# A change to a kernel

A Trainium2 kernel in Tile for eight cores. Each change is traced through the code before it is run; then its result is given, and at the end why.

## The inputs

From the reference program:

~~~python
kernel_name = 'mk_xattn_ffn_d1_seqx_r4_1e1269'
~~~

The reference program's inputs, by name, type and shape, before any split over the cores:

~~~text
x: bfloat16 [4, 512, 512]
ctx_512: bfloat16 [4, 512, 128]
L0_xattn_W0: bfloat16 [8, 128, 64]
L0_xattn_a_self0: bfloat16 [8, 64]
L0_xattn_a_neigh0: bfloat16 [8, 64]
L0_xattn_b0: bfloat16 [8, 64]
L0_xattn_W1: bfloat16 [8, 512, 64]
L0_xattn_a_self1: bfloat16 [8, 64]
L0_xattn_a_neigh1: bfloat16 [8, 64]
L0_xattn_b1: bfloat16 [8, 64]
L0_ffn_gate_up_proj: bfloat16 [4, 512, 1024]
L0_ffn_down_proj: bfloat16 [4, 512, 512]
~~~

## The kernel

This version passes the check below.

~~~python
from concourse import bass, mybir
from concourse.libnrt import (
    TRN2_NUM_CORES_PER_NODE,
    PhysicalAddress,
    get_dma_mask_from_physical,
    logical_to_physical_core_id,
)
from concourse.masks import make_identity
BF = mybir.dt.bfloat16
F32 = mybir.dt.float32
ALU = mybir.AluOpType
ACTF = mybir.ActivationFunctionType
ENG = mybir.EngineType
H = 8
O = 64
MASKV = -10000000000.0
def input_shard_spec():
    pair = ("core_a", "core_b")
    return {"x": (pair, "hbm", None), "ctx_512": (pair, None, None)}
def _route(arm, dst_rank):
    logical = arm.logical
    target = logical - logical % 8 + dst_rank
    phys = logical_to_physical_core_id(target, arm.node_id_4, trn_type="TRN2")
    mask = get_dma_mask_from_physical(arm.pa.phys, phys)
    return PhysicalAddress.from_phys(phys), mask
def kernel(tc, ins, outs):
    nc = tc.nc
    PE, ACT, DVE, POOL, SP = nc.tensor, nc.scalar, nc.vector, nc.gpsimd, nc.sync
    ins = {k: v[tuple(slice(None) for _ in v.shape)] for k, v in ins.items()}
    x, ctx, out = ins["x"], ins["ctx_512"], outs[0]
    out = out[tuple(slice(None) for _ in out.shape)]
    with (
        tc.sbuf_pool(name="const", bufs=1) as cp,
        tc.sbuf_pool(name="work", bufs=2) as wp,
        tc.psum_pool(name="big", bufs=4) as pb,
        tc.psum_pool(name="tp", bufs=2) as pt,
        tc.psum_pool(name="acc", bufs=2) as pa,
    ):
        hT = cp.tile([128, 2, 4, 128], BF, name="hT")
        hTm = cp.tile([128, 2, 4, 128], BF, name="hTm")
        gath = cp.tile([128, 8, 2, 512], BF, name="gath")
        with tc.collective(
            replica_groups=[list(range(8))], shared_outs=[hTm[:], gath[:]], sems=5
        ) as cc, tc.manual_schedule(
            engines={ENG.PE, ENG.Activation, ENG.DVE, ENG.Pool}
        ):
            ident = cp.tile([128, 128], BF, name="ident")
            make_identity(nc, ident[:])
            W0 = cp.tile([128, H, O], BF, name="W0")
            ACT.dma_start(W0[:], ins["L0_xattn_W0"].rearrange("h f o -> f h o"))
            hf = SP.snap(SP.partition_id() % 2)
            own, oth = hf * 256, 256 - hf * 256
            ctx_sb = cp.tile([128, 4, 128], BF, name="ctx_sb")
            for k, off in ((0, own), (1, oth)):
                SP.dma_start(
                    ctx_sb[64 * k : 64 * k + 64, :, :],
                    ctx[0, bass.ds(off, 256), :].rearrange("(g q) f -> g q f", q=4),
                )
            a_nat = [cp.tile([16, 2, O], BF, name="a_nat%d" % l) for l in range(2)]
            def load_a(l):
                for k, nm in enumerate(("a_self", "a_neigh")):
                    POOL.dma_start(a_nat[l][8 * k : 8 * k + 8, 0, :], ins["L0_xattn_%s%d" % (nm, l)])
            load_a(0)
            xm = cp.tile([128, 2, 2, 256], BF, name="xm")
            x_nat = cp.tile([128, 2, 512], BF, name="x_nat")
            xv = x[0].rearrange("(g b e) c -> e g b c", b=2, e=2)
            for k, off in ((0, own), (1, oth)):
                SP.dma_start(xm[:, :, k, :], xv[:, :, :, bass.ds(off, 256)])
            warm = cp.tile([128, 1], F32, name="warm")
            ACT.activation(warm[:], nc.const_aps.tensor(0.0, [128, 1], F32), ACTF.Exp)
            brow = cp.tile([128, 2, 512], BF, name="brow")
            DVE.memset(brow[:], 0.0)
            for l in range(2):
                SP.dma_start(
                    brow[0:1, l, :], ins["L0_xattn_b%d" % l].rearrange("h o -> (h o)").unsqueeze(0)
                )
            W1 = cp.tile([128, 4, H, O], BF, name="W1")
            for kc in range(4):
                SP.dma_start(
                    W1[:, kc],
                    ins["L0_xattn_W1"][:, 128 * kc : 128 * kc + 128, :].rearrange("h f o -> f h o"),
                )
            for e2 in range(2):
                SP.dma_start(x_nat[64 * e2 : 64 * e2 + 64, :, :], xv[e2])
            Wgu = cp.tile([128, 4, 4, 1024], BF, name="Wgu")
            Wd = cp.tile([128, 4, 4, 512], BF, name="Wd")
            for e in range(4):
                SP.dma_start(
                    Wgu[:, e], ins["L0_ffn_gate_up_proj"][e].rearrange("(k p) d -> p k d", p=128)
                )
                SP.dma_start(
                    Wd[:, e], ins["L0_ffn_down_proj"][e].rearrange("(k p) d -> p k d", p=128)
                )
            wa0 = cp.tile([128, 128], BF, name="wa0")
            POOL.memset(wa0[:], 0.0)
            pm = cp.tile([128, 4], F32, name="pm")
            POOL.memset(pm[:], 0.0)
            for lo, c, val in ((32, 0, 0.2), (0, 1, 1.0), (0, 2, 0.2), (32, 3, 1.0)):
                POOL.memset(pm[lo : lo + 8, c : c + 1], val)
            amask = cp.tile([128, 4, 2, 8], BF, name="amask")
            POOL.memset(amask[:], 0.0)
            for h2 in range(2):
                for c in range(4):
                    POOL.memset(amask[64 * h2 : 64 * h2 + 64, c, :, 2 * c + h2], 1.0)
            mhalf = cp.tile([128, 2], F32, name="mhalf")
            POOL.memset(mhalf[:], -0.5)
            feat = [cp.tile([128, 4, H, O + 1], BF, name="feat%d" % l) for l in range(2)]
            POOL.memset(feat[0][:, :, :, O : O + 1], 1.0)
            load_a(1)
            wa1 = cp.tile([128, 4, 128], BF, name="wa1")
            POOL.memset(wa1[:], 0.0)
            POOL.memset(feat[1][:, :, :, O : O + 1], 1.0)
            dmask = cp.tile([128, 8], BF, name="dmask")
            DVE.tensor_tensor(dmask[:], ident[:, 0:8], ident[:, 32:40], op=ALU.add)
            first = ident[:, 0:1].to_broadcast([128, 128])
            def wt(W, evac):
                WT_ps = pt.tile([128, 4, 128], BF, name="WT_ps", tag="tp")
                for c in range(4):
                    PE.transpose(
                        WT_ps[:, c, :], W[:, 2 * c : 2 * c + 2, :].rearrange("p h o -> p (h o)"), ident[:]
                    )
                WT = wp.tile([128, 4, 128], BF, name="WT")
                evac(WT[:], WT_ps[:])
                return WT
            def times_a(WT, l, wa, evac):
                wa_ps = pt.tile([128, 16], F32, name="wa_ps", tag="tp")
                for c in range(4):
                    PE.matmul(wa_ps[:], WT[:, c, :], A[l][:, c, :], start=c == 0, stop=c == 3)
                evac(
                    wa[:, 0:64].rearrange("p (s k) -> p s k", s=2)[:, :, 0:8],
                    wa_ps[:].rearrange("p (s k) -> p s k", s=2),
                )
            def rstd_of(mv, name):
                rstd = cp.tile([128, 1], F32, name=name + "_rstd")
                ve = cp.tile([128, 1], F32, name=name + "_ve")
                DVE.tensor_scalar(ve[:], mv[:, 1:2], 1e-5, None, op0=ALU.add)
                POOL.tensor_tensor(rstd[:], ve[:], mhalf[:, 0:1], op=ALU.pow)
                return rstd
            M = cp.tile([128, 2, 512], F32, name="M")
            def mask_stats(b):
                st = wp.tile([128, 6], F32, name="ln1_st")
                mv = wp.tile([128, 2], F32, name="ln1_mv")
                DVE.bn_stats(st[:], xm[:, b].rearrange("p k c -> p (k c)"))
                DVE.bn_aggr(mv[:], st[:])
                return mv, rstd_of(mv, "ln1_%d" % b)
            def mask(b, mv, rstd, eng):
                ma = wp.tile([128, 1], F32, name="ma")
                mb = wp.tile([128, 1], F32, name="mb")
                DVE.tensor_scalar(ma[:], rstd[:], -MASKV, None, op0=ALU.mult)
                DVE.scalar_tensor_tensor(mb[:], mv[:, 0:1], -1.0, ma[:], op0=ALU.mult, op1=ALU.mult)
                DVE.tensor_scalar(mb[:], mb[:], MASKV, None, op0=ALU.add)
                for k in range(2):
                    eng.tensor_scalar(
                        M[:, b, 256 * k : 256 * k + 256].rearrange("p (q g) -> p g q", q=4),
                        xm[:, b, k, :].rearrange("p (g q) -> p g q", q=4),
                        ma[:], mb[:], op0=ALU.mult, op1=ALU.add,
                    )
            def project(l, jc, pieces, pool=pt, tag="tp"):
                f_ps = pool.tile([128, 512], F32, name="f_ps", tag=tag)
                for k, (wgt, mv) in enumerate(pieces):
                    PE.matmul(f_ps[:], wgt, mv, start=k == 0, stop=False)
                PE.matmul(f_ps[:], first, brow[:, l, :], start=False, stop=True)
                ACT.copy(feat[l][:, jc, :, 0:O], f_ps[:].rearrange("p (h o) -> p h o", h=H))
            rhs = [cp.tile([128, 512], BF, name="rhs%d" % l) for l in range(2)]
            lhs = [cp.tile([128, 2, H, 128], BF, name="lhs%d" % l) for l in range(2)]
            sb = [cp.tile([128, 2, 128], BF, name="sb%d" % l) for l in range(2)]
            def make_rhs(l, c0, r_ps, eng=DVE):
                n = r_ps.shape[-1]
                dst = rhs[l][:, c0 : c0 + n]
                if eng is ACT:
                    ACT.activation(dst, r_ps, ACTF.Identity, bias=pm[:, 1:2], scale=pm[:, 0:1])
                else:
                    DVE.tensor_scalar(dst, r_ps, pm[:, 0:1], pm[:, 1:2], op0=ALU.mult, op1=ALU.add)
            def make_sb(l, b, r_ps, eng=DVE):
                if eng is ACT:
                    ACT.activation(
                        sb[l][:, b, :], r_ps, ACTF.Identity, bias=pm[:, 3:4], scale=pm[:, 2:3]
                    )
                else:
                    DVE.tensor_scalar(
                        sb[l][:, b, :], r_ps, pm[:, 2:3], pm[:, 3:4], op0=ALU.mult, op1=ALU.add
                    )
            def make_lhs(l, b, h0, h1, eng):
                eng.tensor_tensor(
                    lhs[l][:, b, h0:h1, :],
                    sb[l][:, b, :].unsqueeze(1).to_broadcast([128, h1 - h0, 128]),
                    dmask[:, h0:h1].unsqueeze(2).to_broadcast([128, h1 - h0, 128]),
                    op=ALU.mult,
                )
            class Attention:
                def __init__(self, l, out):
                    self.l, self.out = l, out
                    self.zt, self.Rt, self.pt_, self.ot = {}, {}, {}, {}
                    self.pTs, self.pTp, self.vx = {}, {}, {}
                def z(self, i, k):
                    b, hp = divmod(i, 4)
                    z_ps = self.zt[i, k] = pb.tile([128, 512], F32, name="z_ps", tag="big")
                    PE.matmul(
                        z_ps[:], lhs[self.l][:, b, 2 * hp + k, :], rhs[self.l][:], start=True, stop=True
                    )
                def relu(self, i, k):
                    R = self.Rt[i, k] = wp.tile([128, 512], BF, name="R", bufs=4)
                    ACT.activation(R[:], self.zt[i, k][:], ACTF.Relu, scale=4.0)
                def add(self, i, k):
                    PE.matmul(
                        self.zt[i, k][:], ident[:], self.Rt[i, k][:],
                        start=False, stop=True, skip_group_check=True,
                    )
                def soft(self, i, k):
                    ne = wp.tile([128, 512], F32, name="ne", bufs=4)
                    nm = wp.tile([128, 1], F32, name="nm", bufs=6)
                    DVE.tensor_tensor_reduce(
                        ne[:], self.zt[i, k][:], M[:, i // 4, :], scale=-1.0, scalar=3.0e38,
                        op0=ALU.add, op1=ALU.min, accum_out=nm[:],
                    )
                    p = self.pt_[i, k] = wp.tile([128, 512], BF, name="p", bufs=4)
                    ACT.activation(p[:], ne[:], ACTF.Exp, bias=nm[:], scale=-1.0)
                def trans(self, i, k):
                    if k == 0:
                        self.pTp[i] = pt.tile([128, 2, 4, 128], BF, name="pT_ps", tag="tp")
                        self.pTs[i] = wp.tile([128, 2, 4, 128], BF, name="pT", bufs=2)
                    for jc in range(4):
                        PE.transpose(
                            self.pTp[i][:, k, jc, :], self.pt_[i, k][:, 128 * jc : 128 * jc + 128], ident[:]
                        )
                def evac(self, i, ks=slice(0, 2)):
                    DVE.tensor_copy(self.pTs[i][:, ks], self.pTp[i][:, ks])
                def mul(self, i, k):
                    if k == 0 and (i >= 6 or i % 2 == 0):
                        o_ps = pa.tile([128, 4, O + 1], F32, name="o_ps", tag="acc")
                        self.ot[i] = o_ps[:, 0:2]
                        if i < 6:
                            self.ot[i, "pair"] = o_ps
                            self.ot[i + 1] = o_ps[:, 2:4]
                    pT = self.pTs[i, k] if i == 7 else self.pTs[i][:, k]
                    for jc in range(4):
                        PE.matmul(
                            self.ot[i][:, k, :], pT[:, jc, :],
                            feat[self.l][:, jc, 2 * (i % 4) + k, :], start=jc == 0, stop=jc == 3,
                        )
                def norm(self, i, n):
                    o = self.ot[i, "pair"] if n == 2 else self.ot[i]
                    rinv = wp.tile([128, 4], F32, name="rinv")[:, 0 : 2 * n]
                    v = wp.tile([128, 4, O], F32, name="v")[:, 0 : 2 * n]
                    ex = wp.tile([128, 4, O], F32, name="ex")[:, 0 : 2 * n]
                    DVE.reciprocal(rinv, o[:, :, O])
                    DVE.tensor_tensor(
                        v, o[:, :, 0:O], rinv.unsqueeze(2).to_broadcast([128, 2 * n, O]), op=ALU.mult
                    )
                    self.vx[i] = (v, ex)
                def expo(self, i):
                    v, ex = self.vx[i]
                    ACT.activation(ex, v, ACTF.Exp)
                def elu(self, i, n):
                    v, ex = self.vx[i]
                    self.out(i // 4, slice(2 * (i % 4), 2 * (i % 4) + 2 * n), v, ex)
                def start(self):
                    for k in range(2):
                        self.z(0, k)
                        self.relu(0, k)
                    for k in range(2):
                        self.z(1, k)
                    for k in range(2):
                        self.add(0, k)
                def step(self, i, fill=lambda where: None):
                    ahead = i + 1 < 8
                    if ahead and i > 0:
                        self.relu(i + 1, 0)
                    self.soft(i, 0)
                    fill("a")
                    if ahead:
                        if i == 0:
                            self.relu(i + 1, 0)
                        self.relu(i + 1, 1)
                    self.soft(i, 1)
                    if i >= 1:
                        self.trans(i - 1, 1)
                    if i >= 2:
                        self.mul(i - 2, 0)
                        self.mul(i - 2, 1)
                    if i + 2 < 8:
                        self.z(i + 2, 0)
                    if ahead:
                        self.add(i + 1, 0)
                    if i >= 1:
                        self.evac(i - 1)
                    if i >= 3 and i % 2 == 1:
                        self.norm(i - 3, 2)
                        self.expo(i - 3)
                    if i >= 4 and i % 2 == 0:
                        self.elu(i - 4, 2)
                    fill("b")
                    if i < 7:
                        self.trans(i, 0)
                    if i + 2 < 8:
                        self.z(i + 2, 1)
                    if ahead:
                        self.add(i + 1, 1)
                    fill("c")
                def last(self, fill=lambda: None):
                    self.soft(7, 0)
                    self.soft(7, 1)
                    self.trans(6, 1)
                    self.mul(5, 0)
                    self.mul(5, 1)
                    self.evac(6)
                    fill()
                    for k in range(2):
                        t7 = pt.tile([128, 4, 128], BF, name="pT_ps7", tag="tp")
                        s7 = self.pTs[7, k] = wp.tile([128, 4, 128], BF, name="pT7")
                        for jc in range(4):
                            PE.transpose(
                                t7[:, jc, :], self.pt_[7, k][:, 128 * jc : 128 * jc + 128], ident[:]
                            )
                        if k == 0:
                            DVE.tensor_copy(s7[:], t7[:])
                            self.norm(4, 2)
                            self.mul(6, 0)
                            self.mul(6, 1)
                        else:
                            ACT.copy(s7[:], t7[:])
                    self.mul(7, 0)
                    self.mul(7, 1)
                    self.expo(4)
                def rest(self, fill=lambda: None):
                    self.norm(6, 1)
                    self.expo(6)
                    self.elu(4, 2)
                    self.norm(7, 1)
                    self.expo(7)
                    self.elu(6, 1)
                    fill()
                    self.elu(7, 1)
            zero = cp.tile([128, 512], BF, name="zero")
            DVE.memset(zero[:], 0.0)
            def heat(n, pool=pb, tag="big"):
                h_ps = pool.tile([128, 512], F32, name="h_ps", tag=tag)
                for _ in range(n):
                    PE.matmul(h_ps[:], zero[:, 0:128], zero[:], start=True, stop=True)
            heat(7)
            cT_ps = pt.tile([128, 4, 128], BF, name="cT_ps", tag="tp")
            for q in range(4):
                PE.transpose(cT_ps[:, q, :], ctx_sb[:, q, :], ident[:])
            ctxT = cp.tile([128, 2, 4, 64], BF, name="ctxT")
            DVE.tensor_copy(
                ctxT[:].rearrange("p t q g -> p q t g"),
                cT_ps[:].rearrange("p q (t g) -> p q t g", t=2),
            )
            WT0 = wt(W0, ACT.copy)
            A = [cp.tile([128, 4, 16], BF, name="A%d" % l) for l in range(2)]
            def make_A(l):
                DVE.tensor_copy(a_nat[l][:, 1, :], a_nat[l][:, 0, :])
                aT_ps = pt.tile([128, 16], BF, name="aT_ps", tag="tp")
                PE.transpose(aT_ps[:], a_nat[l][:].rearrange("p d o -> p (d o)"), ident[0:16, 0:16])
                aT = wp.tile([128, 16], BF, name="aT")
                DVE.tensor_copy(aT[:], aT_ps[:])
                DVE.tensor_tensor(
                    A[l][:],
                    amask[:].rearrange("p c s h -> p c (s h)"),
                    aT[:].unsqueeze(1).to_broadcast([128, 4, 16]),
                    op=ALU.mult,
                )
            heat(1)
            make_A(0)
            heat(1)
            cflat = ctxT[:].rearrange("p t q g -> p (t q g)")
            W0f = W0[:].rearrange("p h o -> p (h o)")
            def feat0(jc):
                project(0, jc, [(cflat[:, 128 * jc : 128 * jc + 128], W0f)])
            times_a(WT0, 0, wa0[:], DVE.tensor_copy)
            heat(1)
            rs_ps = pt.tile([128, 256], F32, name="rs_ps", tag="tp")
            PE.matmul(rs_ps[:], wa0[:], cflat[:, 0:256], start=True, stop=True)
            rn_ps = pa.tile([128, 512], F32, name="rn_ps", tag="acc")
            PE.matmul(rn_ps[:], wa0[:], cflat, start=True, stop=True)
            make_sb(0, 0, rs_ps[:, 0:128])
            make_rhs(0, 0, rn_ps[:], ACT)
            make_lhs(0, 0, 0, 2, DVE)
            feat0(0)
            feat0(1)
            mv_0, rstd_0 = mask_stats(0)
            make_lhs(0, 0, 2, 4, DVE)
            make_sb(0, 1, rs_ps[:, 128:256])
            mask(0, mv_0, rstd_0, DVE)
            make_lhs(0, 0, 4, 8, POOL)
            hb = [cp.tile([128, H, O], BF, name="hb%d" % b) for b in range(2)]
            def out0(b, hs, v, ex):
                DVE.tensor_scalar(ex, ex, 1.0, -1.0, op0=ALU.min, op1=ALU.add)
                DVE.tensor_tensor(hb[b][:, hs, :], v, ex, op=ALU.max)
            at0 = Attention(0, out0)
            at0.start()
            hh = (hT, hTm)
            W1f = [W1[:, kc].rearrange("p h o -> p (h o)") for kc in range(4)]
            hTp = {}
            def h_trans(b, kcs):
                if b not in hTp:
                    hTp[b] = pt.tile([128, 4, 128], BF, name="hT_ps", tag="tp")
                hflat = hb[b][:].rearrange("p h o -> p (h o)")
                for kc in kcs:
                    PE.transpose(hTp[b][:, kc, :], hflat[:, 128 * kc : 128 * kc + 128], ident[:])
                if kcs[-1] == 3:
                    DVE.tensor_copy(hT[:, b], hTp[b][:])
            def send_h(b):
                for arm in tc.SwitchCoreId([ENG.Pool], n=4 * TRN2_NUM_CORES_PER_NODE):
                    r = arm.logical % 8
                    to, mask = _route(arm, r ^ 1)
                    cc.remote_dma(
                        hTm[:, b], hT[:, b], remote_sem=cc.sems[b],
                        pid=to.pnc, routing_id=to.rid, dma_engine_mask=mask,
                    )
                cc.wait_inc(cc.sems[b], 16, acquire=[hTm[:, b]])
            def rows1(t, b, eng=DVE):
                r_ps = pb.tile([128, 128], F32, name="r_ps1", tag="big")
                for kc in range(4):
                    PE.matmul(
                        r_ps[:], wa1[:, kc, :], hh[t][:, b, kc, :], start=kc == 0, stop=kc == 3
                    )
                if t == 0:
                    make_sb(1, b, r_ps[:], eng)
                make_rhs(1, 256 * t + 128 * b, r_ps[:], eng)
            def feat1(t, b, **kw):
                project(1, 2 * t + b, [(hh[t][:, b, kc, :], W1f[kc]) for kc in range(4)], **kw)
            WT1 = {}
            def fill0(i):
                def fill(where):
                    if where == "a" and i == 0:
                        feat0(2)
                    if where == "b" and i == 0:
                        feat0(3)
                        mv_1, rstd_1 = mask_stats(1)
                        mask(1, mv_1, rstd_1, POOL)
                        make_lhs(0, 1, 0, 4, POOL)
                        make_lhs(0, 1, 4, 8, POOL)
                    if where == "b" and i == 1:
                        make_A(1)
                    if where == "b" and 3 <= i < 7:
                        times_a(WT1[i - 3], 1, wa1[:, i - 3, :], DVE.tensor_copy)
                    if where == "c" and 2 <= i < 6:
                        WT1[i - 2] = wt(W1[:, i - 2], ACT.copy if i % 2 else DVE.tensor_copy)
                    if where == "c" and i == 6:
                        h_trans(0, (0, 1, 2, 3))
                        send_h(0)
                return fill
            for i in range(7):
                at0.step(i, fill0(i))
            at0.last(lambda: rows1(0, 0, ACT))
            make_lhs(1, 0, 0, 4, POOL)
            make_lhs(1, 0, 4, 8, POOL)
            on_big = dict(pool=pb, tag="big")
            feat1(0, 0, **on_big)
            at0.rest(lambda: h_trans(1, (0, 1, 2)))
            h_trans(1, (3,))
            send_h(1)
            rows1(1, 0, ACT)
            feat1(1, 0, **on_big)
            rows1(0, 1)
            make_lhs(1, 1, 0, 4, POOL)
            make_lhs(1, 1, 4, 8, POOL)
            heat(3)
            rows1(1, 1)
            x2 = cp.tile([128, 2, 512], F32, name="x2")
            xm1 = cp.tile([128, 2, 512], F32, name="xm1")
            obuf = cp.tile([128, 2, 512], BF, name="obuf")
            st2 = [cp.tile([128, n, 6], F32, name="st2_%d" % n) for n in (2, 4)]
            ov = out.rearrange("b (hf g bl e) c -> e bl g (b hf) c", hf=2, bl=2, e=2)
            def out1(b, hs, v, ex):
                cols = slice(64 * hs.start, 64 * hs.stop)
                vf = v.rearrange("p h o -> p (h o)")
                ef = ex.rearrange("p h o -> p (h o)")
                POOL.tensor_tensor(vf, vf, x_nat[:, b, cols], op=ALU.add)
                DVE.scalar_tensor_tensor(ef, ef, 1.0, xm1[:, b, cols], op0=ALU.min, op1=ALU.add)
                DVE.tensor_tensor(x2[:, b, cols], vf, ef, op=ALU.max)
                w = (256, 128)[b]
                for c in range(cols.start, cols.stop, w):
                    DVE.bn_stats(st2[b][:, c // w, :], x2[:, b, c : c + w])
            xT, yp, gu, th, it, mvr = {}, {}, {}, {}, {}, {}
            def ffn_stats(b):
                mv2 = wp.tile([128, 2], F32, name="mv2")
                DVE.bn_aggr(mv2[:], st2[b][:].rearrange("p a s -> p (a s)"))
                mvr[b] = (mv2, rstd_of(mv2, "ln2_%d" % b))
            def ffn_norm(b):
                mv2, rstd2 = mvr[b]
                xn = wp.tile([128, 512], BF, name="xn")
                xT_ps = pt.tile([128, 4, 128], BF, name="xT_ps", tag="tp")
                for half in range(2):
                    cols = slice(256 * half, 256 * half + 256)
                    DVE.tensor_scalar(
                        xn[:, cols], x2[:, b, cols], mv2[:, 0:1], rstd2[:],
                        op0=ALU.subtract, op1=ALU.mult,
                    )
                    for kc in (2 * half, 2 * half + 1):
                        PE.transpose(xT_ps[:, kc, :], xn[:, 128 * kc : 128 * kc + 128], ident[:])
                xT[b] = wp.tile([128, 4, 128], BF, name="xT")
                DVE.tensor_copy(xT[b][:], xT_ps[:])
            def ffn_gu(b, e2, part):
                e = 2 * b + e2
                gu[b, e2, part] = pb.tile([128, 256], F32, name="gu_ps", tag="big")
                for d in range(4):
                    for kc in range(4):
                        PE.matmul(
                            gu[b, e2, part][:, 64 * d : 64 * d + 64],
                            Wgu[:, e, kc, 512 * part + 128 * d : 512 * part + 128 * d + 128],
                            xT[b][:, kc, 64 * e2 : 64 * e2 + 64],
                            start=kc == 0, stop=kc == 3,
                        )
                if part == 0:
                    th[b, e2] = wp.tile([128, 256], F32, name="th")
                    ACT.activation(th[b, e2][:], gu[b, e2, 0][:], ACTF.Tanh, scale=0.5)
            def ffn_act(b, e2, part):
                t, g = th[b, e2], gu[b, e2, part]
                if part == 0:
                    DVE.scalar_tensor_tensor(
                        t[:], t[:], 1.0, g[:], op0=ALU.add, op1=ALU.mult
                    )
                else:
                    it[b, e2] = wp.tile([128, 256], BF, name="it")
                    DVE.scalar_tensor_tensor(
                        it[b, e2][:], t[:], 0.5, g[:], op0=ALU.mult, op1=ALU.mult
                    )
            def ffn_down(b, e2):
                e = 2 * b + e2
                ps = slice(64 * e2, 64 * e2 + 64)
                yp[b, e2] = pa.tile([128, 512], F32, name="y_ps", tag="acc")
                for kc in range(4):
                    PE.matmul(
                        yp[b, e2][ps, :], it[b, e2][:, 64 * kc : 64 * kc + 64], Wd[:, e, kc, :],
                        start=kc == 0, stop=kc == 3,
                    )
            def ffn_out(b, e2):
                ps = slice(64 * e2, 64 * e2 + 64)
                DVE.tensor_tensor(obuf[ps, b, :], yp[b, e2][ps, :], x2[ps, b, :], op=ALU.add)
            def gather(piece, b, es):
                ps = slice(64 * es[0], 64 * es[-1] + 64)
                sem = cc.sems[2 + piece]
                for arm in tc.SwitchCoreId([ENG.Pool, ENG.SP], n=4 * TRN2_NUM_CORES_PER_NODE):
                    r = arm.logical % 8
                    if r == 0:
                        for e2 in es:
                            hs = slice(64 * e2, 64 * e2 + 64)
                            SP.dma_start(ov[e2, b][:, 0:1], obuf[hs, b : b + 1, :])
                        total = sum(bin(_route_mask(arm, s)).count("1") for s in range(1, 8))
                        cc.wait_inc(sem, total, acquire=[gath[ps, :, b, :]])
                        for e2 in es:
                            hs = slice(64 * e2, 64 * e2 + 64)
                            SP.dma_start(ov[e2, b][:, 1:8], gath[hs, 1:8, b, :])
                    else:
                        to, mask = _route(arm, 0)
                        cc.remote_dma(
                            gath[ps, r, b, :], obuf[ps, b, :], remote_sem=sem,
                            pid=to.pnc, routing_id=to.rid, dma_engine_mask=mask,
                        )
            at1 = Attention(1, out1)
            POOL.tensor_scalar(xm1[:], x_nat[:], 1.0, -1.0, op0=ALU.mult, op1=ALU.add)
            at1.start()
            def fill1(i):
                def fill(where):
                    if where == "a" and i == 0:
                        feat1(0, 1)
                    if where == "b" and i == 0:
                        feat1(1, 1)
                    if where == "c" and i == 6:
                        ffn_stats(0)
                return fill
            for i in range(7):
                at1.step(i, fill1(i))
            at1.last()
            ffn_norm(0)
            at1.rest()
            for e2 in range(2):
                ffn_gu(0, e2, 0)
                ffn_gu(0, e2, 1)
            ffn_stats(1)
            ffn_act(0, 0, 0)
            ffn_act(0, 0, 1)
            ffn_down(0, 0)
            ffn_norm(1)
            ffn_act(0, 1, 0)
            ffn_act(0, 1, 1)
            ffn_out(0, 0)
            ffn_gu(1, 0, 0)
            ffn_gu(1, 0, 1)
            ffn_down(0, 1)
            ffn_act(1, 0, 0)
            ffn_act(1, 0, 1)
            ffn_gu(1, 1, 0)
            ffn_gu(1, 1, 1)
            ffn_out(0, 1)
            gather(0, 0, (0, 1))
            ffn_down(1, 0)
            ffn_act(1, 1, 0)
            ffn_act(1, 1, 1)
            ffn_out(1, 0)
            gather(1, 1, (0,))
            ffn_down(1, 1)
            ffn_out(1, 1)
            gather(2, 1, (1,))
def _route_mask(arm, src_rank):
    base = arm.logical - arm.logical % 8
    src = logical_to_physical_core_id(base + src_rank, arm.node_id_4, trn_type="TRN2")
    return get_dma_mask_from_physical(src, arm.pa.phys)
~~~

## The check

Each version is built for the chip and then run in the instruction-level simulator with its race detector on. The run must end, and the outputs must be finite and agree with the reference within bounds. A version can fail by a data race, a semaphore race, a deadlock, NaN or inf, wrong values, a read of memory that it has not written, or a refusal by the build. The simulator fills memory that was never written with NaN and refuses most reads of bytes that still belong to an earlier tile. Tile gives a tile its slot at its first write; tiles of one tag take their slots in the order in which the code first writes them, while other ready work may be reordered; a deadlock over slots is found when the kernel is built.

## Change 1, to the kernel above

~~~diff
--- before.py
+++ after.py
@@ -113,20 +113,24 @@
             dmask = cp.tile([128, 8], BF, name="dmask")
             DVE.tensor_tensor(dmask[:], ident[:, 0:8], ident[:, 32:40], op=ALU.add)
             first = ident[:, 0:1].to_broadcast([128, 128])
-            def wt(W, evac):
+            def wt(W):
                 WT_ps = pt.tile([128, 4, 128], BF, name="WT_ps", tag="tp")
                 for c in range(4):
                     PE.transpose(
                         WT_ps[:, c, :], W[:, 2 * c : 2 * c + 2, :].rearrange("p h o -> p (h o)"), ident[:]
                     )
+                return WT_ps
+            def wt_out(WT_ps, evac):
                 WT = wp.tile([128, 4, 128], BF, name="WT")
                 evac(WT[:], WT_ps[:])
                 return WT
-            def times_a(WT, l, wa, evac):
-                wa_ps = pt.tile([128, 16], F32, name="wa_ps", tag="tp")
+            def times_a(WT, l):
+                wa_ps = pa.tile([128, 16], F32, name="wa_ps", tag="acc")
                 for c in range(4):
                     PE.matmul(wa_ps[:], WT[:, c, :], A[l][:, c, :], start=c == 0, stop=c == 3)
-                evac(
+                return wa_ps
+            def wa_out(wa_ps, wa):
+                DVE.tensor_copy(
                     wa[:, 0:64].rearrange("p (s k) -> p s k", s=2)[:, :, 0:8],
                     wa_ps[:].rearrange("p (s k) -> p s k", s=2),
                 )
@@ -155,11 +159,13 @@
                         xm[:, b, k, :].rearrange("p (g q) -> p g q", q=4),
                         ma[:], mb[:], op0=ALU.mult, op1=ALU.add,
                     )
-            def project(l, jc, pieces, pool=pt, tag="tp"):
+            def project(l, pieces, pool=pt, tag="tp"):
                 f_ps = pool.tile([128, 512], F32, name="f_ps", tag=tag)
                 for k, (wgt, mv) in enumerate(pieces):
                     PE.matmul(f_ps[:], wgt, mv, start=k == 0, stop=False)
                 PE.matmul(f_ps[:], first, brow[:, l, :], start=False, stop=True)
+                return f_ps
+            def project_out(l, jc, f_ps):
                 ACT.copy(feat[l][:, jc, :, 0:O], f_ps[:].rearrange("p (h o) -> p h o", h=H))
             rhs = [cp.tile([128, 512], BF, name="rhs%d" % l) for l in range(2)]
             lhs = [cp.tile([128, 2, H, 128], BF, name="lhs%d" % l) for l in range(2)]
@@ -240,9 +246,9 @@
                         )
                 def norm(self, i, n):
                     o = self.ot[i, "pair"] if n == 2 else self.ot[i]
-                    rinv = wp.tile([128, 4], F32, name="rinv")[:, 0 : 2 * n]
-                    v = wp.tile([128, 4, O], F32, name="v")[:, 0 : 2 * n]
-                    ex = wp.tile([128, 4, O], F32, name="ex")[:, 0 : 2 * n]
+                    rinv = wp.tile([128, 4], F32, name="rinv", bufs=4)[:, 0 : 2 * n]
+                    v = wp.tile([128, 4, O], F32, name="v", bufs=4)[:, 0 : 2 * n]
+                    ex = wp.tile([128, 4, O], F32, name="ex", bufs=4)[:, 0 : 2 * n]
                     DVE.reciprocal(rinv, o[:, :, O])
                     DVE.tensor_tensor(
                         v, o[:, :, 0:O], rinv.unsqueeze(2).to_broadcast([128, 2 * n, O]), op=ALU.mult
@@ -254,7 +260,7 @@
                 def elu(self, i, n):
                     v, ex = self.vx[i]
                     self.out(i // 4, slice(2 * (i % 4), 2 * (i % 4) + 2 * n), v, ex)
-                def start(self):
+                def start(self, fill):
                     for k in range(2):
                         self.z(0, k)
                         self.relu(0, k)
@@ -262,16 +268,14 @@
                         self.z(1, k)
                     for k in range(2):
                         self.add(0, k)
+                    fill()
                 def step(self, i, fill=lambda where: None):
-                    ahead = i + 1 < 8
-                    if ahead and i > 0:
-                        self.relu(i + 1, 0)
+                    self.relu(i + 1, 0)
                     self.soft(i, 0)
+                    if i >= 4 and i % 2 == 0:
+                        self.expo(i - 4)
                     fill("a")
-                    if ahead:
-                        if i == 0:
-                            self.relu(i + 1, 0)
-                        self.relu(i + 1, 1)
+                    self.relu(i + 1, 1)
                     self.soft(i, 1)
                     if i >= 1:
                         self.trans(i - 1, 1)
@@ -280,31 +284,27 @@
                         self.mul(i - 2, 1)
                     if i + 2 < 8:
                         self.z(i + 2, 0)
-                    if ahead:
-                        self.add(i + 1, 0)
+                    self.add(i + 1, 0)
                     if i >= 1:
                         self.evac(i - 1)
                     if i >= 3 and i % 2 == 1:
                         self.norm(i - 3, 2)
-                        self.expo(i - 3)
                     if i >= 4 and i % 2 == 0:
                         self.elu(i - 4, 2)
-                    fill("b")
-                    if i < 7:
-                        self.trans(i, 0)
+                    self.trans(i, 0)
                     if i + 2 < 8:
                         self.z(i + 2, 1)
-                    if ahead:
-                        self.add(i + 1, 1)
+                    self.add(i + 1, 1)
                     fill("c")
-                def last(self, fill=lambda: None):
+                def last(self, fill):
                     self.soft(7, 0)
+                    fill("a")
                     self.soft(7, 1)
                     self.trans(6, 1)
                     self.mul(5, 0)
                     self.mul(5, 1)
                     self.evac(6)
-                    fill()
+                    fill("b")
                     for k in range(2):
                         t7 = pt.tile([128, 4, 128], BF, name="pT_ps7", tag="tp")
                         s7 = self.pTs[7, k] = wp.tile([128, 4, 128], BF, name="pT7")
@@ -322,14 +322,14 @@
                     self.mul(7, 0)
                     self.mul(7, 1)
                     self.expo(4)
-                def rest(self, fill=lambda: None):
                     self.norm(6, 1)
                     self.expo(6)
-                    self.elu(4, 2)
+                    fill("c")
                     self.norm(7, 1)
                     self.expo(7)
+                    self.elu(4, 2)
                     self.elu(6, 1)
-                    fill()
+                    fill("d")
                     self.elu(7, 1)
             zero = cp.tile([128, 512], BF, name="zero")
             DVE.memset(zero[:], 0.0)
@@ -346,12 +346,14 @@
                 ctxT[:].rearrange("p t q g -> p q t g"),
                 cT_ps[:].rearrange("p q (t g) -> p q t g", t=2),
             )
-            WT0 = wt(W0, ACT.copy)
+            WT0 = wt_out(wt(W0), ACT.copy)
             A = [cp.tile([128, 4, 16], BF, name="A%d" % l) for l in range(2)]
-            def make_A(l):
+            def a_trans(l):
                 DVE.tensor_copy(a_nat[l][:, 1, :], a_nat[l][:, 0, :])
                 aT_ps = pt.tile([128, 16], BF, name="aT_ps", tag="tp")
                 PE.transpose(aT_ps[:], a_nat[l][:].rearrange("p d o -> p (d o)"), ident[0:16, 0:16])
+                return aT_ps
+            def make_A(l, aT_ps):
                 aT = wp.tile([128, 16], BF, name="aT")
                 DVE.tensor_copy(aT[:], aT_ps[:])
                 DVE.tensor_tensor(
@@ -361,13 +363,13 @@
                     op=ALU.mult,
                 )
             heat(1)
-            make_A(0)
+            make_A(0, a_trans(0))
             heat(1)
             cflat = ctxT[:].rearrange("p t q g -> p (t q g)")
             W0f = W0[:].rearrange("p h o -> p (h o)")
             def feat0(jc):
-                project(0, jc, [(cflat[:, 128 * jc : 128 * jc + 128], W0f)])
-            times_a(WT0, 0, wa0[:], DVE.tensor_copy)
+                return project(0, [(cflat[:, 128 * jc : 128 * jc + 128], W0f)])
+            wa_out(times_a(WT0, 0), wa0[:])
             heat(1)
             rs_ps = pt.tile([128, 256], F32, name="rs_ps", tag="tp")
             PE.matmul(rs_ps[:], wa0[:], cflat[:, 0:256], start=True, stop=True)
@@ -376,8 +378,7 @@
             make_sb(0, 0, rs_ps[:, 0:128])
             make_rhs(0, 0, rn_ps[:], ACT)
             make_lhs(0, 0, 0, 2, DVE)
-            feat0(0)
-            feat0(1)
+            project_out(0, 0, feat0(0))
             mv_0, rstd_0 = mask_stats(0)
             make_lhs(0, 0, 2, 4, DVE)
             make_sb(0, 1, rs_ps[:, 128:256])
@@ -388,7 +389,10 @@
                 DVE.tensor_scalar(ex, ex, 1.0, -1.0, op0=ALU.min, op1=ALU.add)
                 DVE.tensor_tensor(hb[b][:, hs, :], v, ex, op=ALU.max)
             at0 = Attention(0, out0)
-            at0.start()
+            fp0 = {}
+            def start0():
+                fp0[1] = feat0(1)
+            at0.start(start0)
             hh = (hT, hTm)
             W1f = [W1[:, kc].rearrange("p h o -> p (h o)") for kc in range(4)]
             hTp = {}
@@ -398,8 +402,8 @@
                 hflat = hb[b][:].rearrange("p h o -> p (h o)")
                 for kc in kcs:
                     PE.transpose(hTp[b][:, kc, :], hflat[:, 128 * kc : 128 * kc + 128], ident[:])
-                if kcs[-1] == 3:
-                    DVE.tensor_copy(hT[:, b], hTp[b][:])
+            def h_out(b):
+                DVE.tensor_copy(hT[:, b], hTp[b][:])
             def send_h(b):
                 for arm in tc.SwitchCoreId([ENG.Pool], n=4 * TRN2_NUM_CORES_PER_NODE):
                     r = arm.logical % 8
@@ -419,50 +423,72 @@
                     make_sb(1, b, r_ps[:], eng)
                 make_rhs(1, 256 * t + 128 * b, r_ps[:], eng)
             def feat1(t, b, **kw):
-                project(1, 2 * t + b, [(hh[t][:, b, kc, :], W1f[kc]) for kc in range(4)], **kw)
-            WT1 = {}
+                return project(1, [(hh[t][:, b, kc, :], W1f[kc]) for kc in range(4)], **kw)
+            def feat1_out(t, b, f_ps):
+                project_out(1, 2 * t + b, f_ps)
+            WTp, WT1, wap, keep = {}, {}, {}, {}
             def fill0(i):
                 def fill(where):
-                    if where == "a" and i == 0:
-                        feat0(2)
-                    if where == "b" and i == 0:
-                        feat0(3)
-                        mv_1, rstd_1 = mask_stats(1)
-                        mask(1, mv_1, rstd_1, POOL)
-                        make_lhs(0, 1, 0, 4, POOL)
-                        make_lhs(0, 1, 4, 8, POOL)
-                    if where == "b" and i == 1:
-                        make_A(1)
-                    if where == "b" and 3 <= i < 7:
-                        times_a(WT1[i - 3], 1, wa1[:, i - 3, :], DVE.tensor_copy)
-                    if where == "c" and 2 <= i < 6:
-                        WT1[i - 2] = wt(W1[:, i - 2], ACT.copy if i % 2 else DVE.tensor_copy)
-                    if where == "c" and i == 6:
-                        h_trans(0, (0, 1, 2, 3))
-                        send_h(0)
+                    if where == "a":
+                        if i == 0:
+                            project_out(0, 1, fp0[1])
+                            fp0[2] = feat0(2)
+                            keep["aT"] = a_trans(1)
+                        if i == 1:
+                            project_out(0, 2, fp0[2])
+                            make_A(1, keep["aT"])
+                            keep["mv"] = mask_stats(1)
+                            fp0[3] = feat0(3)
+                        if i == 2:
+                            project_out(0, 3, fp0[3])
+                            make_lhs(0, 1, 0, 4, POOL)
+                            mask(1, *keep["mv"], POOL)
+                            make_lhs(0, 1, 4, 8, POOL)
+                        if 2 <= i < 6:
+                            kc = i - 2
+                            WT1[kc] = wt_out(WTp[kc], ACT.copy if kc % 2 else DVE.tensor_copy)
+                        if 3 <= i < 7:
+                            wa_out(wap[i - 3], wa1[:, i - 3, :])
+                    if where == "c":
+                        if 2 <= i < 6:
+                            wap[i - 2] = times_a(WT1[i - 2], 1)
+                        if 1 <= i < 5:
+                            WTp[i - 1] = wt(W1[:, i - 1])
+                        if i == 6:
+                            h_trans(0, (0, 1, 2, 3))
                 return fill
             for i in range(7):
                 at0.step(i, fill0(i))
-            at0.last(lambda: rows1(0, 0, ACT))
-            make_lhs(1, 0, 0, 4, POOL)
-            make_lhs(1, 0, 4, 8, POOL)
             on_big = dict(pool=pb, tag="big")
-            feat1(0, 0, **on_big)
-            at0.rest(lambda: h_trans(1, (0, 1, 2)))
+            def last0(where):
+                if where == "a":
+                    h_out(0)
+                    send_h(0)
+                if where == "b":
+                    rows1(0, 0, ACT)
+                    make_lhs(1, 0, 0, 4, POOL)
+                    make_lhs(1, 0, 4, 8, POOL)
+                if where == "c":
+                    keep["f00"] = feat1(0, 0, **on_big)
+                if where == "d":
+                    feat1_out(0, 0, keep["f00"])
+                    h_trans(1, (0, 1, 2))
+            at0.last(last0)
             h_trans(1, (3,))
+            h_out(1)
             send_h(1)
             rows1(1, 0, ACT)
-            feat1(1, 0, **on_big)
+            f10 = feat1(1, 0, **on_big)
             rows1(0, 1)
+            feat1_out(1, 0, f10)
             make_lhs(1, 1, 0, 4, POOL)
             make_lhs(1, 1, 4, 8, POOL)
-            heat(3)
+            feat1_out(0, 1, feat1(0, 1, **on_big))
             rows1(1, 1)
             x2 = cp.tile([128, 2, 512], F32, name="x2")
             xm1 = cp.tile([128, 2, 512], F32, name="xm1")
             obuf = cp.tile([128, 2, 512], BF, name="obuf")
             st2 = [cp.tile([128, n, 6], F32, name="st2_%d" % n) for n in (2, 4)]
-            ov = out.rearrange("b (hf g bl e) c -> e bl g (b hf) c", hf=2, bl=2, e=2)
             def out1(b, hs, v, ex):
                 cols = slice(64 * hs.start, 64 * hs.stop)
                 vf = v.rearrange("p h o -> p (h o)")
@@ -482,16 +508,24 @@
                 mv2, rstd2 = mvr[b]
                 xn = wp.tile([128, 512], BF, name="xn")
                 xT_ps = pt.tile([128, 4, 128], BF, name="xT_ps", tag="tp")
+                if b == 0:
+                    sh = wp.tile([128, 1], F32, name="sh")
+                    POOL.tensor_tensor(sh[:], mv2[:, 0:1], rstd2[:], op=ALU.mult)
+                    POOL.tensor_scalar(sh[:], sh[:], -1.0, 0.0, op0=ALU.mult, op1=ALU.add)
+                    POOL.tensor_scalar(
+                        xn[:], x2[:, b, :], rstd2[:], sh[:], op0=ALU.mult, op1=ALU.add
+                    )
                 for half in range(2):
                     cols = slice(256 * half, 256 * half + 256)
-                    DVE.tensor_scalar(
-                        xn[:, cols], x2[:, b, cols], mv2[:, 0:1], rstd2[:],
-                        op0=ALU.subtract, op1=ALU.mult,
-                    )
+                    if b == 1:
+                        DVE.tensor_scalar(
+                            xn[:, cols], x2[:, b, cols], mv2[:, 0:1], rstd2[:],
+                            op0=ALU.subtract, op1=ALU.mult,
+                        )
                     for kc in (2 * half, 2 * half + 1):
                         PE.transpose(xT_ps[:, kc, :], xn[:, 128 * kc : 128 * kc + 128], ident[:])
                 xT[b] = wp.tile([128, 4, 128], BF, name="xT")
-                DVE.tensor_copy(xT[b][:], xT_ps[:])
+                ACT.copy(xT[b][:], xT_ps[:])
             def ffn_gu(b, e2, part):
                 e = 2 * b + e2
                 gu[b, e2, part] = pb.tile([128, 256], F32, name="gu_ps", tag="big")
@@ -504,7 +538,7 @@
                             start=kc == 0, stop=kc == 3,
                         )
                 if part == 0:
-                    th[b, e2] = wp.tile([128, 256], F32, name="th")
+                    th[b, e2] = wp.tile([128, 256], F32, name="th", bufs=4)
                     ACT.activation(th[b, e2][:], gu[b, e2, 0][:], ACTF.Tanh, scale=0.5)
             def ffn_act(b, e2, part):
                 t, g = th[b, e2], gu[b, e2, part]
@@ -513,7 +547,7 @@
                         t[:], t[:], 1.0, g[:], op0=ALU.add, op1=ALU.mult
                     )
                 else:
-                    it[b, e2] = wp.tile([128, 256], BF, name="it")
+                    it[b, e2] = wp.tile([128, 256], BF, name="it", bufs=4)
                     DVE.scalar_tensor_tensor(
                         it[b, e2][:], t[:], 0.5, g[:], op0=ALU.mult, op1=ALU.mult
                     )
@@ -529,20 +563,21 @@
             def ffn_out(b, e2):
                 ps = slice(64 * e2, 64 * e2 + 64)
                 DVE.tensor_tensor(obuf[ps, b, :], yp[b, e2][ps, :], x2[ps, b, :], op=ALU.add)
+            ov2 = out.rearrange("b (hf g bl e) c -> bl e g (b hf) c", hf=2, bl=2, e=2)
             def gather(piece, b, es):
                 ps = slice(64 * es[0], 64 * es[-1] + 64)
                 sem = cc.sems[2 + piece]
+                dst = ov2[b] if len(es) == 2 else ov2[b][es[0]]
                 for arm in tc.SwitchCoreId([ENG.Pool, ENG.SP], n=4 * TRN2_NUM_CORES_PER_NODE):
                     r = arm.logical % 8
                     if r == 0:
-                        for e2 in es:
-                            hs = slice(64 * e2, 64 * e2 + 64)
-                            SP.dma_start(ov[e2, b][:, 0:1], obuf[hs, b : b + 1, :])
+                        SP.dma_start(dst[..., 0:1, :], obuf[ps, b : b + 1, :])
                         total = sum(bin(_route_mask(arm, s)).count("1") for s in range(1, 8))
                         cc.wait_inc(sem, total, acquire=[gath[ps, :, b, :]])
                         for e2 in es:
-                            hs = slice(64 * e2, 64 * e2 + 64)
-                            SP.dma_start(ov[e2, b][:, 1:8], gath[hs, 1:8, b, :])
+                            SP.dma_start(
+                                ov2[b][e2][:, 1:8, :], gath[64 * e2 : 64 * e2 + 64, 1:8, b, :]
+                            )
                     else:
                         to, mask = _route(arm, 0)
                         cc.remote_dma(
@@ -551,41 +586,44 @@
                         )
             at1 = Attention(1, out1)
             POOL.tensor_scalar(xm1[:], x_nat[:], 1.0, -1.0, op0=ALU.mult, op1=ALU.add)
-            at1.start()
+            at1.start(lambda: None)
             def fill1(i):
                 def fill(where):
                     if where == "a" and i == 0:
-                        feat1(0, 1)
-                    if where == "b" and i == 0:
-                        feat1(1, 1)
+                        keep["f11"] = feat1(1, 1)
+                    if where == "a" and i == 1:
+                        feat1_out(1, 1, keep["f11"])
                     if where == "c" and i == 6:
                         ffn_stats(0)
                 return fill
             for i in range(7):
                 at1.step(i, fill1(i))
-            at1.last()
-            ffn_norm(0)
-            at1.rest()
-            for e2 in range(2):
-                ffn_gu(0, e2, 0)
-                ffn_gu(0, e2, 1)
+            def last1(where):
+                if where == "c":
+                    ffn_norm(0)
+                    ffn_gu(0, 0, 0)
+                    ffn_gu(0, 0, 1)
+                if where == "d":
+                    ffn_act(0, 0, 0)
+                    ffn_gu(0, 1, 0)
+                    ffn_gu(0, 1, 1)
+            at1.last(last1)
             ffn_stats(1)
-            ffn_act(0, 0, 0)
             ffn_act(0, 0, 1)
             ffn_down(0, 0)
+            ffn_act(0, 1, 0)
             ffn_norm(1)
-            ffn_act(0, 1, 0)
             ffn_act(0, 1, 1)
             ffn_out(0, 0)
             ffn_gu(1, 0, 0)
+            ffn_down(0, 1)
             ffn_gu(1, 0, 1)
-            ffn_down(0, 1)
+            ffn_out(0, 1)
+            gather(0, 0, (0, 1))
             ffn_act(1, 0, 0)
             ffn_act(1, 0, 1)
             ffn_gu(1, 1, 0)
             ffn_gu(1, 1, 1)
-            ffn_out(0, 1)
-            gather(0, 0, (0, 1))
             ffn_down(1, 0)
             ffn_act(1, 1, 0)
             ffn_act(1, 1, 1)
~~~

### Trace

1. Hunks in order.
- `wt` splits into `wt`/`wt_out`, and `times_a` into `times_a`/`wa_out`. `wa_ps` moves from tag `tp` to `acc`.
- `project` returns `f_ps`; `project_out` evacuates it.
- `norm`: `rinv`, `v`, `ex` go to `bufs=4`.
- `start`, `step`, `last`: fills are moved, `expo` comes later, and `rest` is merged into `last`.
- `make_A` splits off `a_trans`; the `wt`/`times_a`/`feat0` calls are re-timed in `fill0`; `h_out` and `last0` are new.
- `heat(3)` is replaced by `feat1(0, 1)` on `big`.
- `ffn_norm(0)` is computed on Pool through `sh`; `xT` is evacuated by ACT; `th`, `it` go to `bufs=4`.
- `gather` uses `ov2`; piece 0 stores core 0's own rows of both `e` halves in one DMA.
- The order of attention 1 and of the FFN calls changes.

2. Prologue, tag `tp` (2 slots). First writes: cT(1), WT(2), aT(3), rs(4), f0(5), f1(6). Tile 5 needs 3 free, which the `aT` copy in `make_A(0, ...)` does. Tile 6, in `start0`, needs 4 or 5 free; the last read of 4 is `make_sb(0, 1, rs_ps[:, 128:256])` on DVE, earlier in the code. It follows `mask_stats(0)`, whose Pool `pow` waits only on DVE's `ve`. This closes.

3. Step 0. `project_out(0, 1, fp0[1])` frees 6; f2 is 7 and the new `a_trans(1)` tile is 8. Then `self.trans(i, 0)` first writes pT0, tile 9. Does PE block there for ever? Tile 7 is read by `project_out(0, 2, fp0[2])` and tile 8 by `make_A(1, keep["aT"])`, both in step 1, later in the code than PE's wait.
ACT must first pass relu(1,1), the exp of soft(0,1), relu(2,0) and the exp of soft(1,0). relu(2,0) needs z(2,0), and soft(1,0) needs add(1,0). In `step` both `self.z(i + 2, 0)` and `self.add(i + 1, 0)` precede `self.trans(i, 0)`. DVE reaches `make_A` after the same soft(1,0). No reader needs z(2,1) or add(1,1), which sit behind the blocked PE. The wait ends.

4. Step 1. f3 is tile 10, using the other of those two slots. PE then does trans(0,1), z(3,0), add(2,0), trans(1,0) as tile 11. `evac(0)` frees 9 once trans(0,1) and soft(1,1) are done; add(1,1) precedes f3 on PE. Fill "c" puts `wt(W1[:, 0])` in tile 12, which waits for `project_out(0, 3, fp0[3])` in step 2. ACT needs relu(3,0) and soft(2,0) before that: z(3,0) and add(2,0) are already on PE ahead of the wait. The same shape closes again.

5. Steps 2 to 6, `tp`. Step 2: pT2(13) and wt1(14) use the slots freed by evac(1) and by `wt_out(WTp[0], ...)`. Middle, step 4: pT4 and wt3 after evac(3) and `wt_out` of kc 2. Step 6: pT6, then hT_ps after evac(5). `wt` runs for i=1..4 with kc=0..3, `wt_out` for i=2..5, `times_a` for i=2..5, `wa_out` for i=3..6. Each producer precedes its consumer by name. The third WT in its ring of two, WT1[1], reuses WT0; WT1[2] (step 4) reuses WT1[0], read by `times_a` in step 2.

6. Tag `acc` (2 slots): wa0, rn, o0 (step 2), wap0 (step 2 c), wap1 (3 c), o2 (step 4), wap2, wap3, o4 (step 6), o6, o7. wap0 is freed by `wa_out` at step 3 "a", before wap1. o2 finds o0 freed by `norm(0, 2)` in step 3. o4 finds o2 freed in step 5 and wap3 in step 6 "a". o7 needs `norm(4, 2)`, which is in the k==0 branch before `self.mul(7, 0)` and depends only on mul(4) and mul(5). No cycle.

7. Values in layer 0. lhs b=1 is written at step 2 "a" on Pool, before z(4,0) in the same step. M[:,1] is written there too, before soft(4). feat jc 3 is written at step 2 "a", before mul(0) in step 2. `expo(i - 4)` follows the norm of step i-1 and precedes `elu(i - 4, 2)`. hb[0] is complete at step 6 (elu(2,2)) before `h_trans(0, ...)`.
In `last`, elu(4,2) and elu(6,1) write heads 0 to 5 before fill "d" transposes kc 0..2; kc 3 follows elu(7,1). Both `h_out` calls precede their `send_h`, and semaphores 0 and 1 keep one wait of 16 each.

8. Layer 1 start. On `big`: r(0,0), f00, r(1,0), f10, r(0,1), f01, r(1,1), each with its reader within four tiles. feat[1] blocks 0, 2, 1 are written before attention, block 3 at step 1 "a", and mul(0) is in step 2. f11 on `tp` is freed there as well; trans(0,0) uses the slot of hT(1), freed by `h_out(1)`. All four rhs quarters are written before at1.

9. Pool normalisation. `sh` = mean·rstd, then negated, then `xn = x2*rstd + sh`, equal to the old formula. All operands are in SBUF, so the rule in the Trainium skill's GPSIMD reference that it cannot touch PSUM is kept. Its warning about Q7 cores concerns partitions of a different core; here each partition reads its own. x2[:,0] is complete after step 6. ACT's `xT` copy reads PSUM, which it may. ACT waiting for this Pool work makes no cycle: Pool's `out1` adds for elu(4) come later and nothing earlier needs them.

10. FFN rings. Four gu tiles of b=0 fill `big` after z(7,*) is read. gu(1,0,0) reuses gu(0,0,0), read by tanh and `ffn_act(0, 0, 0)`; gu(1,0,1) reuses gu(0,0,1); gu(1,1,*) reuse gu(0,1,*). Every reader precedes. `y_ps` for (1,0) needs ffn_out(0,0), which is earlier. `obuf` b=0 is complete after ffn_out(0,1), just before `gather(0, ...)`.

11. Gather. `dst[..., 0:1, :]` for piece 0 is [2, 64, 1, 512] while `obuf[ps, b : b + 1, :]` is [128, 1, 512]. Element order agrees: partition 64·e+g against (e, g). Does the DMA accept unequal shapes? Sizes are equal and the SBUF side keeps partitions in dim 0; the DRAM side reduces to three dims. The Trainium skill warns about later SBUF dims stepping partitions, but no such dim is written here. Whether the builder accepts or re-splits it is not decided by the printed lines. The gath stores still loop over `e2` with equal shapes [64, 7, 512]. Semaphore totals are unchanged.

12. Ring growth is about 7 KiB, while constants and work tiles come to roughly 160 KiB of 208. No pressure.

13. Weighing. No slot cycle, missing write or semaphore change was found. The riskiest new access is trans(0,0) taking a `tp` slot held by tiles evacuated one step later; `self.z(i + 2, 0)` and `self.add(i + 1, 0)` preceding it close it. The residual doubt is the unequal-shape store of piece 0, which would be a refusal. The forecast is a pass.

Verdict before the run: it passes the check (chance of passing: 76 in 100).

### Result

The version passed the check.

## Why change 1 passed

A near version deadlocked:

~~~text
concourse.bass_interp.DeadlockException: Deadlock detected!
Tile v_1243 (needed by I-1246, InstTensorTensor from kernel.py::253) is waiting for a slot of tag 'v' (without tag= or offset=, a tile's tag is its name) of pool 'work' (bufs=2); all of that tag's slots are held by v_1200, v_1231.
If the tiles on a line above must be live at the same time, raise bufs= for their tag or give some of them another tag.
Core 0, ins I-1247, InstActivation from kernel.py::259 deadlocked waiting for instruction I-1246, InstTensorTensor from kernel.py::253 to complete in instruction I-1247
[cut]
~~~

From that version to this one:

~~~diff
--- before.py
+++ after.py
@@ -247,7 +247,7 @@
                 def norm(self, i, n):
                     o = self.ot[i, "pair"] if n == 2 else self.ot[i]
-                    rinv = wp.tile([128, 4], F32, name="rinv")[:, 0 : 2 * n]
-                    v = wp.tile([128, 4, O], F32, name="v")[:, 0 : 2 * n]
-                    ex = wp.tile([128, 4, O], F32, name="ex")[:, 0 : 2 * n]
+                    rinv = wp.tile([128, 4], F32, name="rinv", bufs=4)[:, 0 : 2 * n]
+                    v = wp.tile([128, 4, O], F32, name="v", bufs=4)[:, 0 : 2 * n]
+                    ex = wp.tile([128, 4, O], F32, name="ex", bufs=4)[:, 0 : 2 * n]
                     DVE.reciprocal(rinv, o[:, :, O])
                     DVE.tensor_tensor(
@@ -539,5 +539,5 @@
                         )
                 if part == 0:
-                    th[b, e2] = wp.tile([128, 256], F32, name="th")
+                    th[b, e2] = wp.tile([128, 256], F32, name="th", bufs=4)
                     ACT.activation(th[b, e2][:], gu[b, e2, 0][:], ACTF.Tanh, scale=0.5)
             def ffn_act(b, e2, part):
@@ -548,5 +548,5 @@
                     )
                 else:
-                    it[b, e2] = wp.tile([128, 256], BF, name="it")
+                    it[b, e2] = wp.tile([128, 256], BF, name="it", bufs=4)
                     DVE.scalar_tensor_tensor(
                         it[b, e2][:], t[:], 0.5, g[:], op0=ALU.mult, op1=ALU.mult
@@ -575,5 +575,8 @@
                         total = sum(bin(_route_mask(arm, s)).count("1") for s in range(1, 8))
                         cc.wait_inc(sem, total, acquire=[gath[ps, :, b, :]])
-                        SP.dma_start(dst[..., 1:8, :], gath[ps, 1:8, b, :])
+                        for e2 in es:
+                            SP.dma_start(
+                                ov2[b][e2][:, 1:8, :], gath[64 * e2 : 64 * e2 + 64, 1:8, b, :]
+                            )
                     else:
                         to, mask = _route(arm, 0)
~~~

The place most likely to break is the tail of `last`. It now runs `self.norm(4, 2)`, `self.norm(6, 1)` and `self.norm(7, 1)` before `self.elu(4, 2)`. Each `norm` writes a `v` tile that its own `elu` reads last, so three `v` tiles are live at once.

The near version left `v` on the pool's default `bufs=2`. Its message says the tile of the tensor_tensor I-1246 waits while v_1200 and v_1231 hold all slots. The tail of `last` is the only place where a third `v` is written while two are live, so these are the `v` tiles of `norm(4, 2)` and `norm(6, 1)`, with I-1246 the multiply of `norm(7, 1)` and I-1247 `expo(7)`.

The release sits in `elu(4, 2)`, behind the stalled write on the same engine. `tc.manual_schedule` lists `ENG.DVE`, so the code order stands and nothing can move the release forward. `bufs=4` on `v` gives the third tile a slot; three of four are used. `ex`, also read by the late `elu`, is first written by ACT: with two slots `expo(7)` would only wait for `elu(4, 2)`, which DVE reaches without it, so its extra slots are not what ends the deadlock.

The kernel before the change was safe with two slots because `rest` placed `self.elu(4, 2)` ahead of `self.norm(7, 1)`.

The deciding rule, that a tile needs a free slot of its tag at its first write, comes from the message and the stated check. A deadlock found while building leaves no program for a chip.

The trace in hindsight. The forecast was right, but the slot that decides the case was never tested. Step 1 records that `rinv`, `v`, `ex` "go to `bufs=4`", and step 12 counts them only as space. No step counts the three `v` tiles live at `norm(7, 1)`.

Step 6 checks that stretch for the `acc` tag alone. Step 13 calls `trans(0,0)` "the riskiest new access"; the near version's run puts the tight place at `v`. Its slot argument for `tp` does hold on recount.

The other counts hold: about 7 KiB of growth, and about 160 KiB in all. The pass settles step 11's open doubt: the builder accepts the unequal-shape store of piece 0.

To carry over. When a change delays the last reader of a ring tile past further writers of the same tag on an engine kept in code order, count the tiles live at the latest writer against `bufs`, for SBUF work tags as well as PSUM tags.
